# A change to a kernel

A Trainium2 kernel in raw Bass. Each change is traced through the code before it is run; then its result is given, and at the end why.

## The inputs

From the reference program:

~~~python
kernel_name = 'mk_prb_d1_jaxref_r4_e0f608'
~~~

The reference program's inputs, by name, type and shape:

~~~text
L0_attn_x: float32 [2, 2048, 512]
L0_attn_qkv_w: float32 [1536, 512]
L0_attn_qkv_norm_w: float32 [512]
L0_attn_proj_w: float32 [512, 512]
L0_attn_proj_norm_w: float32 [512]
L0_attn_norm_w: float32 [512]
L0_attn_s: float32 [16]
L0_ffn_w_gate: float32 [512, 8]
L0_ffn_w_gate_up: float32 [8, 512, 512]
L0_ffn_w_down: float32 [8, 256, 512]
L0_ffn_w_sh_gate_up: float32 [512, 2048]
L0_ffn_w_sh_down: float32 [1024, 512]
~~~

## The kernel

This version passes the check below. Parts that the changes do not touch are left out, as marked.

~~~python
from contextlib import ExitStack
import concourse.bass as bass
from concourse import mybir
ALU = mybir.AluOpType
ACT = mybir.ActivationFunctionType
AX = mybir.AxisListType
F32 = mybir.dt.float32
F16 = mybir.dt.float16
I32 = mybir.dt.int32
P = 128
DIM = 512
HEADS = 16
HD = DIM // HEADS
KT = DIM // P
# ... lines 15 to 26 left out
EXPERTS = 8
TOPK = 2
FFN = 256
FT = FFN // P
PIECES = KT + FT
# ... lines 32 to 50 left out
        q, par, last = step
# ... lines 52 to 71 left out
def build(nc, x, qkv_w, qkv_nw, proj_w, proj_nw, norm_w, s, w_gate, w_gu, w_dn, w_sgu, w_sdn, out):
    B, N, C = x.shape
    NCH = N // P
# ... lines 75 to 80 left out
    xT_dram = nc.dram_tensor("xT_dram", [NCH, P, B, 2 * KT, P], F16, kind="Internal").ap()
# ... lines 82 to 86 left out
    sgu = w_sgu.rearrange("(k p) (h g c) -> g h p k c", p=P, h=2, c=FFN)
    sdn = w_sdn.rearrange("(g f p) c -> g p f c", p=P, f=FT)
    flat = [w.rearrange(f"{d} -> ({d})").rearrange("(p f) -> p f", p=P)
            for w, d in ((w_gu, "e k c"), (w_dn, "e k c"), (w_sgu, "k c"), (w_sdn, "k c"))]
    PART = [w.shape[1] // NCH for w in flat]
    START = [sum(PART[:i]) for i in range(5)]
    setup_ctx = ExitStack()
    with ExitStack() as kept:
        def sb(ctx, name, shape, dt=F32):
            return ctx.enter_context(nc.sbuf_tensor(name, shape, dt))
        setup_sems = []
        def sem(ctx, name):
            s_ = ctx.enter_context(nc.semaphore(name))
            if ctx is setup_ctx:
                setup_sems.append(s_)
            return s_
        ident = sb(kept, "ident", [P, P])
        ones = sb(kept, "ones", [P, P])
        logits = sb(kept, "logits", [P, B, NCH, E])
        wmax = sb(kept, "wmax", [P, 4, NCH])
# ... lines 107 to 111 left out
        wscale = sb(kept, "wscale", [P, 4])
# ... lines 113 to 116 left out
        raw = sb(kept, "raw", [P, 2, PIECES, DIM])
        GROUPS = w_sdn.shape[0] // FFN
        WG = sb(kept, "WG", [P, GROUPS + EXPERTS, KT, 2, 2 * FFN], F16)
        WD = sb(kept, "WD", [P, GROUPS + EXPERTS, FT, 2, DIM], F16)
        x16 = sb(kept, "x16", [P, 2, B, 2 * KT, P], F16)
        work = sb(kept, "work", [P, 2 * START[4]])
        wraw = work[:].rearrange("p (i c) -> p i c", i=2)
        def part(a, b, dt=F32):
            return work[:, a * DIM:b * DIM] if dt == F32 else work[:, a * DIM:b * DIM].bitcast(dt)
        sg = part(0, 1).rearrange("p (f t) -> p f t", f=FT)
        actv = part(1, 3).rearrange("p (s f t) -> p s f t", s=2, f=FT)
        ah = part(3, 4, F16).rearrange("p (s f t) -> p s f t", s=2, f=FT)
        al = part(4, 5, F16).rearrange("p (s f t) -> p s f t", s=2, f=FT)
        ys_unit = part(5, 7).rearrange("p (u c) -> p u c", u=B)
        xh_more = part(7, 9, F16).rearrange("p (r k t) -> p r k t", r=2, t=P)
        rooms = [WG[:].rearrange("p g k s c -> p (g k s c)"), WD[:].rearrange("p g k s c -> p (g k s c)")]
        taken = [0, 0]
        def lent(ctx, name, shape, dt=F32, among=(0, 1)):
# ... lines 135 to 137 left out
            for i in among:
                if taken[i] + halves <= rooms[i].shape[1]:
                    part = rooms[i][0:shape[0], taken[i]:taken[i] + halves]
                    taken[i] += (halves + 15) // 16 * 16
                    part = part if dt == F16 else part.bitcast(dt)
                    dims = "abcdefg"[:len(shape) - 1]
                    return part if len(dims) == 1 else part.rearrange(
# ... lines 145 to 147 left out
        gu_fulls = [sem(kept, f"gu_full_{half}") for half in range(2)]
        UNIT = {x: [sem(kept, f"{x}_{half}") for half in range(2)]
                for x in "sg_ready act_ready ah_ready al_ready".split()}
        x1_out = [sem(kept, f"x1_out{i}") for i in range(2)]
        high = sem(kept, "high")
        split = sem(kept, "split")
        raw_in = [sem(kept, f"raw_in{i}") for i in range(2)]
        sc = kept.enter_context(nc.psum_tensor("sc", [P, 4, DIM], F32))
# ... lines 156 to 184 left out
        hn = raw[:, 0, 0:B]
# ... lines 186 to 196 left out
        names = ("xhigh_ready xlow_ready wmax_ready stats_ready stats_seen mv_ready ve_ready sd_ready rstd_ready xn_ready rve_ready hv_ready hv2_ready hsd_ready "
                 "r_ready r2_ready kscale_ready hn_ready hh_ready hl_ready q_ready k_ready v_ready qlam_ready "
                 "sp_passed o_full logits_ready kvm_ready kS_ready ss1_ready z1_ready sq1_ready g1a_ready "
                 "g1_ready on_ready ss2_ready z2_ready sq2_ready g2a_ready g2_ready on3_ready yh_ready yl_ready "
                 "x1_ready decayed rv_ready oT_ready "
                 "scale_chain top_ready turned_ready spread_ready all_ready wscale_ready scales_ready")
        S = {n: sem(attn, n) for n in names.split()}
        with setup_ctx as c:
# ... lines 205 to 233 left out
            rows = sc
# ... lines 235 to 269 left out
            def _(sp):
# ... lines 271 to 282 left out
                load_group(sp, {"raw": raw, "raw_in": raw_in, "sgu": sgu, "sdn": sdn}, 1)
            @block.scalar
            def _(act):
                with nc.allow_non_contiguous_dma(reason="small vectors laid out as columns"):
                    act.dma_start(s_b[:], s.rearrange("(a h) -> a h", a=1).to_broadcast([P, HEADS])).then_inc(s_in, 16)
                    for dst, src in ((qnw_b, qkv_nw), (nw_b, norm_w), (pnw_b, proj_nw)):
                        act.dma_start(dst[:], src.rearrange("(a h) -> a h", a=1).to_broadcast([P, DIM])).then_inc(nw_in, 16)
# ... lines 290 to 293 left out
                act.activation(lamT[:], nsp[:], ACT.Exp, scale=float(P))
                act.activation(lamrev[:], nsb[:], ACT.Exp, scale=col[:, 0:1])
                for g in range(KT):
                    ins = act.activation(lamq[:, g, :], trow[:], ACT.Exp, scale=nsp[:, g:g + 1])
                ins.then_inc(lam_ready, 1)
                for i, h in enumerate(mask_heads()):
                    act.activation(mask[:, i, :], diff[:], ACT.Exp, scale=nsb[:, h:h + 1]).then_inc(exp_ready, 1)
                act.wait_ge(S["ve_ready"], 1)
                act.activation(sd[:, 0], ve[:, 0], ACT.Sqrt, scale=X_SCALE ** -2).then_inc(S["sd_ready"], 1)
                act.wait_ge(S["hv2_ready"], 1)
                act.activation(hsd[:, 0], hv2[:, 0], ACT.Sqrt).then_inc(S["hsd_ready"], 1)
                for i in range(1, WPARTS - 1):
                    part = slice(i * KT + KT // 2, (i + 1) * KT)
                    act.wait_ge(in_w[i], 16)
                    act.activation(low[:, part], wnat[:, part], ACT.Abs, accum_out=asum[:, i + 2:i + 3]
                                   ).then_inc(sums_ready, 1)
                for u in range(B):
                    act.wait_ge(S["hn_ready"], u + 1)
                    act.activation(hs[:, u, 0], hn[:, u], ACT.Copy).then_inc(S["hh_ready"], 1)
                act.wait_ge(in_w[3], 16)
                act.activation(low[:, QT:], wnat[:, QT:], ACT.Abs, accum_out=asum[:, SUMS:]).then_inc(psum_ready, 1)
                for u in range(B):
                    act.wait_ge(S["xn_ready"], u + 1)
                    act.activation(xs[:, u, 0], xn[:, 0, u], ACT.Copy).then_inc(S["xhigh_ready"], 1)
                for t in range(TILES):
                    act.wait_ge(rows_full, t + 1)
                    act.activation(turned(t), rows[:, t % ROWS].rearrange("p (k c) -> p k c", k=KT), ACT.Copy
# ... lines 321 to 351 left out
            def _(v):
# ... lines 353 to 357 left out
                def abs_sum(i, part):
                    v.tensor_reduce(asum[:, i:i + 1], part, AX.XY, ALU.add, apply_absolute_value=True
# ... lines 360 to 374 left out
                v.sem_inc(S["stats_seen"], 1)
# ... lines 376 to 416 left out
                def ternary(i):
                    q = quant[:, 1:2] if i == WPARTS - 1 else quant[:, 0:1]
                    for a in range(i * KT, (i + 1) * KT, KT // 2):
                        part = slice(a, a + KT // 2)
                        v.tensor_scalar(low[:, part], wnat[:, part], q, -0.5, ALU.mult, ALU.is_lt)
                        v.tensor_scalar(above[:, part], wnat[:, part], q, 0.5, ALU.mult, ALU.is_gt).then_inc(tern_ready, 1)
# ... lines 423 to 488 left out
def load_group(sp, k, g):
    raw, done = k["raw"][:, g % 2], k["raw_in"][g % 2]
    for h in range(2):
        sp.dma_start(raw[:, 0:KT, h * FFN:(h + 1) * FFN], k["sgu"][g, h]).then_inc(done, 16)
    sp.dma_start(raw[:, KT:], k["sdn"][g]).then_inc(done, 16)
def gate_up(pe, gu, x, w, parts=range(2 * FT)):
    for part in parts:
        h, f = part // FT, part % FT
        for kk in range(KT):
            for a, b in PASSES:
                ins = pe.matmul(gu[:, h, f * 2 * P:(f + 1) * 2 * P].rearrange("p (u t) -> p u t", u=2),
                                w[:, kk, b, part * P:(part + 1) * P], x[:, :, a * KT + kk, :],
                                start=(kk == 0 and (a, b) == PASSES[0]),
                                stop=(kk == KT - 1 and (a, b) == PASSES[-1]))
    return ins
def wait_apart(eng, sem, value, passed):
    eng.wait_ge(sem, value)
    eng.sem_inc(passed, 1)
def mask_heads():
    return [HPT * g + 2 * s + jj for s in range(2) for jj in range(2) for g in range(KT)]
def attention(nc, ctx, sb, sem, k):
    ident, logits = k["ident"], k["logits"]
    qkvT, projT, wg16, mask, lamq, lamrev, lamT = (k[x] for x in "qkvT projT wg16 mask lamq lamrev lamT".split())
    nw_b, pnw_b, hw_b, alpha, state = (k[x] for x in "nw_b pnw_b hw_b alpha state".split())
    ident16, ounit, ounit2, xl, xl_in = (k[x] for x in "ident16 ounit ounit2 xl xl_in".split())
    x_steps, x1_steps, xs_steps, NCH, B = k["x_steps"], k["x1_steps"], k["xs_steps"], k["NCH"], k["B"]
    wmax, xT_dram = k["wmax"], k["xT_dram"]
    wtop, wall, wexp, wrec, wscale, esq, gate_inv, up_inv, out_inv = (
        k[x] for x in "wtop wall wexp wrec wscale esq gate_inv up_inv out_inv".split())
    WG, WD, raw, raw_in, sc, x_ins, gu_fulls, high, split = (
        k[x] for x in "WG WD raw raw_in sc x_ins gu_fulls high split".split())
    xn, xs, x16, hn, hs, hT, stats, mv, ve, sd, rstd, rve, hv, hv2, hsd, hT_in, xT_in, S = (
        k[x] for x in "xn xs x16 hn hs hT stats mv ve sd rstd rve hv hv2 hsd hT_in xT_in S".split())
    GROUPS = k["GROUPS"]
    flat, PART, START, wraw, wraw_in = (k[x] for x in "flat PART START wraw wraw_in".split())
    x1, x1_out, UNIT = k["x1_last"], k["x1_out"], k["UNIT"]
    sg, actv, ah, al = (k[x] for x in "sg actv ah al".split())
    assert B == 2 and NCH % 2 == 0 and KT == 4
    with ExitStack() as c:
        T2 = B * P
        xr = sb(c, "xr", [P, B, DIM])
        qT = sb(c, "qT", [P, 2, KT, T2])
        kT = sb(c, "kT", [P, 2, KT, T2])
        qlam = sb(c, "qlam", [P, 2, KT, T2])
        vS = sb(c, "vS", [P, 2, B, DIM])
        probs = sb(c, "probs", [P, B, 2, 2, KT, P])
        oT = sb(c, "oT", [P, B, KT, P])
        kS = sb(c, "kS", [P, B, DIM])
        kvm = sb(c, "kvm", [P, B, KT, P])
        on = sb(c, "on", [P, B, DIM])
        on3 = sb(c, "on3", [P, B, DIM])
# ... lines 540 to 545 stand in the diff
        r2m = sb(c, "r2m", [P, 2, B])
        rc = sb(c, "rc", [P, 2, B])
        rv = sb(c, "rv", [P, 2, B])
        kscale = sb(c, "kscale", [P, 2, B, HEADS])
        ss1 = sb(c, "ss1", [P, B])
        z1 = sb(c, "z1", [P, B])
        sq1 = sb(c, "sq1", [P, B])
        g1a = sb(c, "g1a", [P, B])
        g1 = sb(c, "g1", [P, B])
        ss2 = sb(c, "ss2", [P, B])
        z2 = sb(c, "z2", [P, B])
        sq2 = sb(c, "sq2", [P, B])
        g2a = sb(c, "g2a", [P, B])
        g2 = sb(c, "g2", [P, B])
        ring = [c.enter_context(nc.psum_tensor(f"ring{i}", [P, DIM], F32)) for i in range(Ring.BANKS)]
        o_ps = c.enter_context(nc.psum_tensor("o_ps", [P, DIM], F32))
# ... lines 562 to 567 stand in the diff
        sc_free = [sem(c, f"sc_free{i}") for i in range(2)]
        state_ready = [sem(c, f"state_ready{i}") for i in range(B)]
        block = c.enter_context(nc.Block())
        def run_steps(eng, prologue, step):
            prologue()
            step(0, 0, True, True)
            step(0, 1, True, True)
            with eng.Fori(1, NCH // 2 - 1) as q:
                step(q, 0, True, True)
                step(q, 1, True, True)
            step(NCH // 2 - 1, 0, True, False)
            step(NCH // 2 - 1, 1, False, False)
        def after(q, par):
            return (q, 1) if par == 0 else (q + 1, 0)
        READ = {"rt": "logits_ready", "q": "q_ready", "k": "k_ready", "v": "v_ready",
                "kTr": "kS_ready", "kv": "kvm_ready", "ot": "oT_ready", "proj": "x1_ready"}
# ... lines 584 to 599 left out
        def _(sp):
# ... lines 601 to 604 left out
            def load_xr(q, par):
                n = 2 * q + par
                sp.dma_start(xr[:], x_steps[n] if isinstance(n, int) else x_steps[bass.ds(n, 1)][0]
                             ).then_inc(xr_in, 16)
# ... lines 609 to 615 left out
            def turn_x(q, par):
# ... lines 617 to 620 left out
                for u in range(B):
                    wait_apart(sp, S["xlow_ready"], 2 * n + u + 1, S["sp_passed"])
                    sp.dma_start_transpose(x16[:, par, u], xs[:, u].rearrange("p a c -> p (a c)")).then_inc(xT_in[u], 16)
# ... lines 624 to 628 left out
            def store_x1(u, q, par):
                n = 2 * q + par
                sp.wait_ge(S["x1_ready"], 2 * n + u + 1)
                dst = x1_steps[n] if isinstance(n, int) else x1_steps[bass.ds(n, 1)][0]
                sp.dma_start(dst[:, u], x1[:, u]).then_inc(x1_out[u], 16)
            def load_weights(q, par):
                n = 2 * q + par
                for w, size, a in zip(flat, PART, START):
                    sp.dma_start(wraw[:, par, a:a + size], w[:, bass.ds(n * size, size)]).then_inc(wraw_in[par], 16)
            def store_xT(q, par):
                n = 2 * q + par
                for u in range(B):
                    sp.wait_ge(xT_in[u], 16 * (n + 1))
                sp.dma_start(xT_dram[n] if isinstance(n, int) else xT_dram[bass.ds(n, 1)][0], x16[:, par]
                             ).then_inc(xT_out[par], 16)
            def turn_y(u, q, par):
# ... lines 645 to 650 stand in the diff
                turn_x(0, 0)
                store_xs(0, 0)
                store_xT(0, 0)
                turn_h(0, 1)
            def step(q, par, front, norm):
                n = 2 * q + par
                if norm:
                    sp.wait_ge(S["xn_ready"], 2 * n + 2)
                    load_xl(q + 1, par)
                if front:
                    turn_x(*after(q, par))
                    store_xs(*after(q, par))
# ... lines 663 to 682 stand in the diff
                if norm:
                    turn_h(q + 1, par)
                store_x1(1, q, par)
            run_steps(sp, prologue, step)
            sp.wait_ge(xs_out, 16 * NCH)
            for par in range(2):
                sp.wait_ge(xT_out[par], 16 * (NCH // 2))
        @block.tensor
        def _(pe):
            def router(q, par, st):
                n = 2 * q + par
                for u in range(B):
                    pe.wait_ge(xT_in[u], 16 * (n + 1))
                bank, done = fill(pe, "rt", st)
                for u in range(B):
                    both = slice(2 * u * EXPERTS, 2 * (u + 1) * EXPERTS)
                    for kk in range(KT):
                        pe.matmul(bank[:, both], x16[:, par, u, kk, :], wg16[:, kk].rearrange("p b e -> p (b e)"),
                                  start=(kk == 0), stop=False, skip_group_check=True)
                    for kk in range(KT):
                        ins = pe.matmul(bank[:, 2 * u * EXPERTS:(2 * u + 1) * EXPERTS], x16[:, par, u, KT + kk, :],
# ... lines 704 to 725 left out
            def scores(u, q, par):
# ... lines 727 to 732 left out
                for g in range(KT):
                    for j in range(HPT):
                        rows = slice(HD * j, HD * j + HD)
                        ins = pe.matmul(sc[:, j, g * P:(g + 1) * P], kT[rows, par, g, u * P:(u + 1) * P],
                                        qT[rows, par, g, u * P:(u + 1) * P], start=True, stop=True)
                ins.then_inc(sc_full, 1)
            def k_turn(u, q, par, st):
                bank, done = fill(pe, f"kTr{u}", st)
                for g in range(KT):
                    ins = pe.transpose(bank[:, g * P:(g + 1) * P], kT[:, par, g, u * P:(u + 1) * P], ident[:])
                ins.then_inc(done, 1)
            def outputs(u, q, par, st):
# ... lines 745 to 749 left out
                for g in range(KT):
                    pe.matmul(bank[:, g * P:(g + 1) * P], state[:, u, g, :], qlam[:, par, g, u * P:(u + 1) * P],
# ... lines 752 to 762 left out
            def o_back(u, q, par):
# ... lines 764 to 768 left out
                ins.then_inc(S["o_full"], 1)
# ... lines 770 to 781 left out
            def turn_maxima():
                pe.wait_ge(S["top_ready"], 1)
                pe.wait_ge(S["on_ready"], 2 * NCH - 2)
# ... lines 785 to 804 left out
            def step(q, par, front, norm):
                st = (q, par, not front)
                nxt = after(q, par)
                if front:
# ... lines 809 to 811 left out
                if front:
# ... lines 813 to 816 left out
                if front:
                    outer(0, q, par, st)
                outputs(1, q, par, st)
                if front:
                    project("q0", *nxt, st)
                o_back(1, q, par)
                if front:
                    project("q1", *nxt, st)
                    project("k0", *nxt, st)
                    router(*nxt, st)
                    project("k1", *nxt, st)
                    project("v0", *nxt, st)
                    if not norm:
                        turn_maxima()
                    scores(0, *nxt)
                else:
                    pe.wait_ge(split, KT)
                    pe.wait_ge(x_ins[0][0], 16)
                    gate_up(pe, sc[:, 0:2], x16[:, 0], WG[:, 0]).then_inc(gu_fulls[0], 1)
                proj(0, q, par, st)
                if front:
                    outer(1, q, par, st)
# ... lines 839 to 848 stand in the diff
                n = 2 * q + par
                act.wait_ge(S["ve_ready"], n + 1)
                act.activation(sd[:, par], ve[:, par], ACT.Sqrt, scale=X_SCALE ** -2).then_inc(S["sd_ready"], 1)
                act.wait_ge(S["hv2_ready"], n + 1)
                act.activation(hsd[:, par], hv2[:, par], ACT.Sqrt).then_inc(S["hsd_ready"], 1)
            def x_high(q, par):
                n = 2 * q + par
                act.wait_ge(xs_out, 16 * n)
                for u in range(B):
                    act.wait_ge(S["xn_ready"], 2 * n + u + 1)
                    act.wait_ge(xT_in[u], 16 * n)
                    act.activation(xs[:, u, 0], xn[:, par, u], ACT.Copy).then_inc(S["xhigh_ready"], 1)
            def h_high(u, q, par):
                n = 2 * q + par
                act.wait_ge(S["hn_ready"], 2 * n + u + 1)
                act.wait_ge(hT_in[u], 16 * n)
                act.activation(hs[:, u, 0], hn[:, u], ACT.Copy).then_inc(S["hh_ready"], 1)
            def take(name, q, par, st):
# ... lines 867 to 869 left out
                if name[0] == "v":
                    act.wait_ge(S["rv_ready"], n + 1)
                    act.activation(vS[:, par, i, :], bank[:], ACT.Copy, scale=rv[:, par, i:i + 1]
# ... lines 873 to 875 left out
                if name[0] == "q":
                    if not isinstance(n, int) or n > 1:
                        act.wait_ge(S["qlam_ready"], n - 1)
                    act.activation(qT[:, par, 2 * i:2 * i + 2, :], source, ACT.Copy, scale=Q_SCALE
                                   ).then_inc(S["q_ready"], 1)
                else:
                    act.activation(kT[:, par, 2 * i:2 * i + 2, :], source, ACT.Copy, scale=Q_SCALE
                                   ).then_inc(S["k_ready"], 1)
            def take_oT(u, q, par, st):
                bank = filled(act, f"ot{u}", st)
                act.activation(oT[:, u], bank[:].rearrange("p (g t) -> p g t", g=KT), ACT.Copy
                               ).then_inc(S["oT_ready"], 1)
            def take_kv(u, q, par, st):
# ... lines 889 to 891 left out
                for j in range(HPT):
                    own = slice(HD * j, HD * j + HD)
                    ins = act.activation(kvm[own, u, :, own], bank[own, 0:P].rearrange("p (g e) -> p g e", g=KT),
                                         ACT.Copy)
                ins.then_inc(S["kvm_ready"], 1)
            def o_square(u, q, par):
                n = 2 * q + par
                act.wait_ge(S["o_full"], 2 * n + u + 1)
                act.activation(junk[:, 0], o_ps[:], ACT.Square, accum_out=ss1[:, u:u + 1]).then_inc(S["ss1_ready"], 1)
            def o_root(u, q, par):
                n = 2 * q + par
                act.wait_ge(S["z1_ready"], 2 * n + u + 1)
                act.activation(sq1[:, u:u + 1], z1[:, u:u + 1], ACT.Sqrt).then_inc(S["sq1_ready"], 1)
            def on_squares(u, q, par):
                n = 2 * q + par
                act.wait_ge(S["on_ready"], 2 * n + u + 1)
                act.activation(junk[:, 1 + u], on[:, u], ACT.Square, accum_out=ss2[:, u:u + 1]).then_inc(S["ss2_ready"], 1)
            def on_root(u, q, par):
                n = 2 * q + par
                act.wait_ge(S["z2_ready"], 2 * n + u + 1)
                act.activation(sq2[:, u:u + 1], z2[:, u:u + 1], ACT.Sqrt).then_inc(S["sq2_ready"], 1)
            def y_high(u, q, par):
                n = 2 * q + par
                act.wait_ge(S["on3_ready"], 2 * n + u + 1)
# ... lines 916 to 925 stand in the diff
                act.wait_ge(S["wscale_ready"], 1)
                act.wait_ge(S["xlow_ready"], 2 * NCH)
                act.wait_ge(S["hn_ready"], 2 * NCH)
                high_group(0, range(PIECES))
                take_oT(0, q, par, st)
                o_square(0, q, par)
                o_root(0, q, par)
                take_oT(1, q, par, st)
                high_group(1, range(0, 1))
                o_square(1, q, par)
                high_group(1, range(1, 2))
                o_root(1, q, par)
                y_high(0, q, par)
                high_group(1, range(2, 4))
                on_squares(0, q, par)
# ... lines 941 to 956 stand in the diff
                for name in ("q0", "q1", "k0", "k1"):
                    take(name, 0, 0, None)
                for name in ("v0", "v1"):
                    take(name, 0, 0, None)
                for u in range(B):
                    h_high(u, 0, 1)
            def step(q, par, front, norm):
                st = (q, par, not front)
                nxt = after(q, par)
                if not front:
                    last_step(q, par)
                    return
                x_high(*nxt)
                take_oT(0, q, par, st)
                o_square(0, q, par)
# ... lines 972 to 982 left out
                if norm:
# ... lines 984 to 990 left out
                if norm:
                    h_high(0, q + 1, par)
                take("v1", *nxt, st)
                if norm:
# ... lines 995 to 997 left out
        def _(v):
# ... lines 999 to 1001 left out
            def norm_stats(q, par):
                n = 2 * q + par
                v.wait_ge(S["stats_ready"], 2 * n + 2)
                v.sem_inc(S["stats_seen"], 1)
# ... lines 1006 to 1016 left out
            def norm(q, par):
# ... lines 1018 to 1044 left out
            def take_logits(q, par, st):
                n = 2 * q + par
                bank = filled(v, "rt", st)
                dst = logits[:, :, n, :] if isinstance(n, int) else logits[:, :, bass.ds(n, 1), :][:, :, 0, :]
                parts = bank[:, 0:2 * B * EXPERTS].rearrange("p (u b e) -> p u e b", u=B, b=2)
                v.tensor_reduce(dst, parts, AX.X, ALU.add).then_inc(S["logits_ready"], 1)
# ... lines 1051 to 1063 left out
            def top_maxima():
                v.wait_ge(S["wmax_ready"], NCH)
# ... lines 1066 to 1070 left out
                                ).then_inc(S["spread_ready"], 1)
            def weight_scales():
                v.wait_ge(S["all_ready"], 1)
                linked(v.tensor_scalar(wall[:], o_ps[:, P:P + 4], 1e-12, None, ALU.max))
                linked(exponent_floor(v, wexp[:], wall[:]))
                linked(v.reciprocal(wrec[:], wexp[:]))
                v.tensor_scalar(wscale[:], wrec[:], W_POW, None, ALU.mult).then_inc(S["wscale_ready"], 1)
                gu, dn = wexp[:].rearrange("p (s m) -> p m s", s=2)[:, 0], wexp[:].rearrange("p (s m) -> p m s", s=2)[:, 1]
                v.tensor_scalar(gate_inv[:], gu, 1.0 / (W_POW * X_SCALE), None, ALU.mult)
                v.tensor_scalar(up_inv[:], wrec[:].rearrange("p (s m) -> p m s", s=2)[:, 0],
                                2.0 ** -5 / (W_POW * X_SCALE), None, ALU.mult)
                linked(v.tensor_tensor(esq[:], gu, gu, ALU.mult))
                v.scalar_tensor_tensor(out=out_inv[:], in0=esq[:], scalar=2.0 ** 5 / W_POW, in1=dn,
                                       op0=ALU.mult, op1=ALU.mult).then_inc(S["scales_ready"], 1)
            def low_group(g, some):
# ... lines 1086 to 1092 stand in the diff
                v.wait_ge(S["kscale_ready"], n + 1)
                v.wait_ge(sc_full, 2 * n + u + 1)
                for pair in range(2):
                    v.scalar_tensor_tensor(out=probs[:, u, pair].rearrange("p j g t -> p j (g t)"),
                                           in0=sc[:, 2 * pair:2 * pair + 2],
                                           scalar=r[:, par, u:u + 1],
                                           in1=mask[:, 8 * pair:8 * pair + 8].rearrange("p (j g) t -> p j (g t)", j=2),
                                           op0=ALU.mult, op1=ALU.mult).then_inc(sc_free[pair], 1)
            def scaled_k(u, q, par, st):
                bank = filled(v, f"kTr{u}", st)
                v.tensor_tensor(kS[:, u].rearrange("p (h d) -> p h d", d=HD),
                                bank[:].rearrange("p (h d) -> p h d", d=HD),
                                kscale[:, par, u, :, None].to_broadcast([P, HEADS, HD]), ALU.mult
                                ).then_inc(S["kS_ready"], 1)
            def o_mean(u, q, par):
# ... lines 1108 to 1142 left out
            def residual(u, q, par, st):
# ... lines 1144 to 1149 left out
                v.scalar_tensor_tensor(out=x1[:, u], in0=bank[:], scalar=g2[:, c1], in1=xr[:, u],
                                       op0=ALU.mult, op1=ALU.add).then_inc(S["x1_ready"], 1)
            def prologue():
# ... lines 1153 to 1156 left out
                norm(0, 1)
# ... lines 1158 to 1163 left out
            def last_step(q, par):
# ... lines 1165 to 1167 left out
                low_group(0, range(0, 3))
                o_mean(0, q, par)
                low_group(0, range(3, 4))
                normed(0, q, par)
                low_group(0, range(4, PIECES))
                o_mean(1, q, par)
                normed(1, q, par)
                y_low(0, q, par)
                low_group(1, range(0, 2))
                y_low(1, q, par)
                low_group(1, range(2, PIECES))
                for u in range(B):
                    second_norm(u, q, par)
                for u in range(B):
                    second_factor(u, q, par)
                v.wait_ge(UNIT["sg_ready"][0], 1)
                v.scalar_tensor_tensor(out=actv[:, 0], in0=sc[:, 1].rearrange("p (f t) -> p f t", f=FT),
# ... lines 1185 to 1194 stand in the diff
                    return
                st = (q, par, not front)
                nxt = after(q, par)
                scaled_k(0, q, par, st)
                decayed_scores(1, q, par)
                o_mean(0, q, par)
                scaled_k(1, q, par, st)
                normed(0, q, par)
                if has_norm:
                    row_stats(0, q + 1, par)
                    row_stats(1, q + 1, par)
                weight_maxima(*nxt, (1, 2, 3))
                o_mean(1, q, par)
                if has_norm:
                    norm_stats(q + 1, par)
# ... lines 1210 to 1218 left out
                if has_norm:
                    norm_factors(q + 1, par)
                    norm(q + 1, par)
# ... lines 1222 to 1234 left out
        def _(pool):
# ... lines 1236 to 1248 left out
            def decayed_q(q, par):
                n = 2 * q + par
                pool.wait_ge(S["q_ready"], 2 * n + 2)
                pool.tensor_tensor(qlam[:, par].rearrange("p g (u t) -> p g u t", u=B),
                                   qT[:, par].rearrange("p g (u t) -> p g u t", u=B),
# ... lines 1254 to 1275 left out
            def step(q, par, front, norm):
                if front:
# ... lines 1278 to 1280 left out
                if front:
                    decay(1, q, par)
                weighted(1, q, par)
                if front:
                    update(0, q, par)
                if norm:
                    weighted_h(q + 1, par)
                if front:
# ... lines 1289 to 1291 left out
def experts(nc, sb, sem, k):
    ident, ones, logits, ginv = k["ident"], k["ones"], k["logits"], k["ginv"]
    x1_steps, out_steps, xT_dram, xs_dram, y_dram, slot_dram = (
        k[x] for x in "x1_steps out_steps xT_dram xs_dram y_dram slot_dram".split())
    w_gu, w_dn, w_sgu, w_sdn, NCH, B = (k[x] for x in "w_gu w_dn w_sgu w_sdn NCH B".split())
    GROUPS, WG, WD, xT, x_ins, gu_fulls, high, split = (
        k[x] for x in "GROUPS WG WD x16 x_ins gu_fulls high split".split())
    HALF = NCH // 2
    TT = B * NCH
    UNITS = SLOT_TILES + AHEAD
    raw, raw_in = k["raw"], k["raw_in"]
    sg, actv, ah, al, ys_unit, UNIT, x1_out = (k[x] for x in "sg actv ah al ys_unit UNIT x1_out".split())
    wscale, gate_inv, up_inv, out_inv = k["wscale"], k["gate_inv"], k["up_inv"], k["out_inv"]
    sgu, sdn = k["sgu"], k["sdn"]
    rgu = w_gu.rearrange("e (k p) c -> e p k c", p=P)
    rdn = w_dn.rearrange("e (f p) c -> e p f c", p=P)
    with ExitStack() as c:
# ... lines 1309 to 1317 left out
        xg = [raw[:, b, i].bitcast(F16) for b, i in ((0, 0), (0, 1), (0, 2), (0, 3), (1, 2), (1, 3))]
        xg_in = [sem(c, f"xg_in{i}") for i in range(XG)]
        XH = 6
        xh = [raw[:, b, i].bitcast(F16).rearrange("p (k t) -> p k t", t=P) for b, i in ((0, 4), (0, 5))]
        xh += [k["xh_more"][:, i] for i in range(2)]
        xh += [raw[:, 1, i].bitcast(F16).rearrange("p (k t) -> p k t", t=P) for i in (4, 5)]
        EARLY = 4
        turned = [sem(c, f"turned{i}") for i in range(XH)]
        sc = k["sc"]
        gu_whole = [sc[:, 0:2], sc[:, 2:4]]
        gu_half = [sc[:, 0], sc[:, 2]]
# ... lines 1329 to 1339 left out
        def expert_of(pe, r):
            e = pe.value_load(unit_e[0:1, r:r + 1], min_val=GROUPS, max_val=GROUPS + EXPERTS - 1)
# ... lines 1342 to 1370 left out
        def shared(half):
# ... lines 1372 to 1374 left out
            S = {x: sem(c, f"{x}_{half}") for x in names.split()} | {x: UNIT[x][half] for x in UNIT}
            S["gu_full"] = gu_fulls[half]
# ... lines 1377 to 1379 left out
            if half == 0:
                room = WG[:, GROUPS + EXPERTS - 5:].rearrange("p g k s c -> p (g k s c)").bitcast(F32)
# ... lines 1382 to 1416 left out
            else:
                gidx = sb(c, f"gidx_{half}", [P, B, 2 * TOPK], I32)
                room = raw[:].rearrange("p b i c -> p (b i) c")
                gy = room[:, 0:2 * B * TOPK].rearrange("p (u i) c -> p u i c", u=B)
                x1o = room[:, 2 * B * TOPK:2 * B * TOPK + 2 * B].rearrange("p (s u) c -> p s u c", s=2)
                yo = WG[:, GROUPS].rearrange("p k s c -> p (k s c)")[:, 0:2 * B * DIM].bitcast(F32).rearrange(
                    "p (u c) -> p u c", u=B)
                S |= {x: sem(c, x) for x in "gidx_ready half_added gy_added oldsum_ready old_ready".split()}
# ... lines 1425 to 1435 left out
            def unit(q, par, g):
                return GROUPS * (2 * q + par) + g
            def early(q, par):
                return isinstance(q, int) and 2 * q + par < 2
            def pieces(g, late_only):
                if late_only:
                    late = g - GROUPS // 2
                    return range(late * PIECES // 2, (late + 1) * PIECES // 2) if late >= 0 else ()
                more = PIECES - GROUPS
                return range(g + min(g, more), g + 1 + min(g + 1, more))
            def sync(sp):
# ... lines 1447 to 1452 left out
                def raw_routed(q, par):
                    e = 2 * q + par
                    wait_apart(sp, split, PIECES * (e + GROUPS - 1), passed)
                    sp.dma_start(raw[:, par, 0:KT], at_step(rgu, e)).then_inc(raw_in[par], 16)
                    sp.dma_start(raw[:, par, KT:], at_step(rdn, e)).then_inc(raw_in[par], 16)
                    sp.sem_inc(raw_in[par], 16)
                if half == 0:
                    for u in range(B):
                        sp.wait_ge(x1_out[u], 16 * NCH)
# ... lines 1462 to 1465 left out
                def step(q, par, first, last):
# ... lines 1467 to 1489 left out
                    for u in range(B):
                        sp.wait_ge(S["y_read"], B * n + u + 1)
                        dst = at_step(x1_steps if half == 0 else out_steps, n + n0)
                        sp.dma_start(dst[:, u], ys[:, u]).then_inc(y_out[u], 16)
# ... lines 1494 to 1500 left out
            def tensor(pe):
                def step(q, par, first, last):
                    n = 2 * q + par
                    for g in range(GROUPS):
                        i = unit(q, par, g)
                        if not (last and g == GROUPS - 1) and not (half == 0 and first and g == 0):
                            g1 = (g + 1) % GROUPS
# ... lines 1508 to 1510 left out
                            elif half == 0 and first:
                                pe.wait_ge(split, PIECES * (g1 + 1))
                            if not (first and g == 0):
                                pe.wait_ge(S["act_ready"], i)
                            gate_up(pe, gu[g1 % 2], xT[:, p1], WG[:, g1]).then_inc(S["gu_full"], 1)
                        pe.wait_ge(S["al_ready"], i + 1)
                        for u in range(B):
                            if g == 0 and not first:
                                pe.wait_ge(S["y_read"], B * (n - 1) + u + 1)
                            elif g == 0 and half == 1:
                                pe.wait_ge(rows_read, SLOT_TILES)
                            rows = slice(u * P, (u + 1) * P)
                            ins = down(pe, yp[u], (ah[:, g % 2, :, rows], al[:, g % 2, :, rows]), WD[:, g],
                                       g == 0, g == GROUPS - 1)
                            if g == GROUPS - 1:
                                ins.then_inc(S["y_full"], 1)
                        if half == 0 and isinstance(i, int) and i == GROUPS:
                            pe.wait_ge(sel_ready, 1)
                            pe.wait_ge(const_ready, 1)
                            flat = R["sel"].rearrange("p t e -> p (t e)")
                            pe.matmul(rp[:, 0, :], R["earlier"], flat, start=True, stop=True)
                            pe.matmul(rp[:, 1, :], ones[:], flat, start=True, stop=True).then_inc(counts_ready, 1)
                run_steps(pe, step)
                if half == 0:
                    pe.wait_ge(turned[0], 16)
                    pe.wait_ge(split, PIECES * (GROUPS + EXPERTS))
                    pe.wait_ge(S["act_ready"], GROUPS * HALF - 1)
                    first_experts.extend(expert_of(pe, r) for r in range(2))
                    gate_up_rows(pe, gu_half, 0, slot_rows(0), WG[:, first_experts[0]], range(3 * KT)
                                 ).then_inc(rows_full, 1)
            def scalar(act):
                def high_part(place, b, i, gu_scale, dn_scale):
                    dst = WG[:, place, i, 0, :] if i < KT else WD[:, place, i - KT, 0, :]
                    act.activation(dst, raw[:, b, i], ACT.Copy, scale=gu_scale if i < KT else dn_scale).then_inc(high, 1)
                def high_routed(q, par, i):
                    e = 2 * q + par
                    place = e + GROUPS
                    if i == 0:
                        act.wait_ge(raw_in[par], 48 * (q + 1 + GROUPS // 2))
                    if isinstance(e, int):
                        high_part(place, par, i, wscale[:, 0:1], wscale[:, 1:2])
                        return
                    dst = WG[:, bass.ds(place, 1), i, 0, :] if i < KT else WD[:, bass.ds(place, 1), i - KT, 0, :]
                    act.activation(dst, raw[:, par:par + 1, i], ACT.Copy,
                                   scale=wscale[:, 0:1] if i < KT else wscale[:, 1:2]).then_inc(high, 1)
                if half == 0:
                    act.wait_ge(shifted_ready, 1)
                    act.activation(R["pexp"], R["shifted"], ACT.Exp, scale=ginv[:, 0:1]).then_inc(pexp_ready, 1)
                def step(q, par, first, last):
                    for g in range(GROUPS):
                        i = unit(q, par, g)
                        if not (half == 0 and first and g == 0):
                            act.wait_ge(S["gu_full"], i + 1)
                            act.activation(sg[:], gu[g % 2][:, 0].rearrange("p (f t) -> p f t", f=FT), ACT.Silu,
                                           scale=gate_inv[:, 1:2]).then_inc(S["sg_ready"], 1)
                            act.wait_ge(S["act_ready"], i + 1)
                            act.activation(ah[:, g % 2], actv[:, g % 2], ACT.Copy).then_inc(S["ah_ready"], 1)
# ... lines 1568 to 1571 left out
            def vector(v):
# ... lines 1573 to 1577 left out
                def low_part(place, b, i, gu_scale, dn_scale):
                    w = WG[:, place, i] if i < KT else WD[:, place, i - KT]
                    v.scalar_tensor_tensor(out=w[:, 1, :], in0=raw[:, b, i], scalar=gu_scale if i < KT else dn_scale,
                                           in1=w[:, 0, :], op0=ALU.mult, op1=ALU.subtract).then_inc(split, 1)
                def low_group(g):
                    for i in range(PIECES):
                        v.wait_ge(high, PIECES * g + i + 1)
                        low_part(g, g % 2, i, wscale[:, 2:3], wscale[:, 3:4])
                def low_routed(q, par, i):
                    e = 2 * q + par
                    v.wait_ge(high, PIECES * (e + GROUPS) + i + 1)
                    if isinstance(e, int):
                        low_part(e + GROUPS, par, i, wscale[:, 0:1], wscale[:, 1:2])
                        return
                    at_e = bass.ds(e + GROUPS, 1)
                    w = (WG[:, at_e, i, :, :] if i < KT else WD[:, at_e, i - KT, :, :])
                    v.scalar_tensor_tensor(out=w[:, 0, 1, :], in0=raw[:, par, i],
                                           scalar=wscale[:, 0:1] if i < KT else wscale[:, 1:2],
                                           in1=w[:, 0, 0, :], op0=ALU.mult, op1=ALU.subtract).then_inc(split, 1)
# ... lines 1597 to 1636 left out
                    link(v.tensor_tensor(R["before"], R["lower"],
                                         R["tiles"][:, None, :].to_broadcast([P, EXPERTS, EXPERTS]), ALU.mult))
# ... lines 1639 to 1653 left out
                def unit_experts():
# ... lines 1655 to 1658 left out
                    v.tensor_scalar(unit_e[:], R["unitf"], float(EXPERTS - 1), float(GROUPS), ALU.min, ALU.add)
                if half == 0:
# ... lines 1661 to 1663 left out
                    low_group(3)
# ... lines 1665 to 1690 left out
                def step(q, par, first, last):
# ... lines 1692 to 1694 left out
                    for g in range(GROUPS):
# ... lines 1696 to 1707 left out
                        if half == 1 and g == GROUPS - 1:
# ... lines 1709 to 1712 left out
                        if half == 0 and isinstance(i, int) and i < 2 * GROUPS:
# ... lines 1714 to 1718 left out
            def gpsimd(pool):
                if half == 0:
# ... lines 1721 to 1732 left out
                    pool.iota(payload[:, :, :, 0], [[0, TOPK], [NCH * P, B], [P, NCH]], base=0, channel_multiplier=1
# ... lines 1734 to 1736 left out
                    for kk in range(TOPK):
                        for t in range(TT):
                            if t % SENDS == 0:
                                pool.wait_ge(S["gu_full"], 2 * GROUPS + (kk * TT + t) // SENDS)
# ... lines 1741 to 1743 left out
                    pool.wait_ge(split, PIECES * (GROUPS + EXPERTS - 1))
                    pool.wait_ge(slot_in, 16)
                    for r in range(EARLY + XG):
                        if r == EARLY:
                            pool.wait_ge(split, PIECES * (GROUPS + EXPERTS))
# ... lines 1749 to 1774 left out
        def routed():
            cw = sb(c, "cw", [P, 2])
            sg = k["part"](0, 1).rearrange("p (s c) -> p s c", s=2)
            actv = k["part"](1, 2).rearrange("p (s c) -> p s c", s=2)
            ah, al = (k["part"](i, i + 1, F16)[:, 0:2 * FT * P].rearrange("p (s f t) -> p s f t", s=2, f=FT)
                      for i in (3, 4))
            ysb = raw[:, 1, 0:2]
# ... lines 1782 to 1784 left out
            S = {x: sem(c, "r_" + x) for x in names.split()}
# ... lines 1786 to 1815 left out
            def tensor(pe):
                def tile(r, own, nxt):
                    par, last = r % 2, r == SLOT_TILES - 1
                    if not last:
# ... lines 1820 to 1822 left out
                        gate_up_rows(pe, gu, 1 - par, slot_rows(r + 1), WG[:, nxt], FIRST)
# ... lines 1824 to 1827 left out
                    if not last:
                        gate_up_rows(pe, gu, 1 - par, slot_rows(r + 1), WG[:, nxt], REST).then_inc(S["gu_full"], 1)
                    else:
                        pe.wait_ge(x_ins[1][0], 16)
                        gate_up(pe, gu_whole[0], xT[:, 0], WG[:, 0], (0,))
# ... lines 1833 to 1835 left out
                    elif r == 0:
# ... lines 1837 to 1839 left out
                    if last:
                        gate_up(pe, gu_whole[0], xT[:, 0], WG[:, 0], (1, 2, 3)).then_inc(gu_fulls[1], 1)
# ... lines 1842 to 1845 left out
            def scalar(act):
                def y_evac(q, par):
# ... lines 1848 to 1850 left out
                    act.activation(ysb[:, par], yp[par][:], ACT.Copy, scale=out_inv[:, 0:1]).then_inc(S["y_ready"], 1)
                def step(q, par, first):
                    r = 2 * q + par
                    act.wait_ge(S["gu_full"], r + 1)
                    act.activation(sg[:, par], gu[par][:, 0:FFN], ACT.Silu, scale=gate_inv[:, 0:1]
# ... lines 1856 to 1859 left out
                    act.activation(ah[:, par], at[par][:], ACT.Copy).then_inc(S["ah_ready"], 1)
                run_steps(act, step)
                y_evac(SLOT_TILES // 2, 0)
            def vector(v):
# ... lines 1864 to 1870 left out
                def step(q, par, first):
# ... lines 1872 to 1874 left out
                    v.scalar_tensor_tensor(out=actv[:, par], in0=gu[par][:, FFN:2 * FFN], scalar=cw[:, par:par + 1],
# ... lines 1876 to 1922 left out
~~~

## The check

Each version is built for the chip and then run in the instruction-level simulator with its race detector on. The run must end, and the outputs must be finite and agree with the reference within bounds. A version can fail by a data race, a semaphore race, a deadlock, NaN or inf, wrong values, a read of memory that it has not written, or a refusal by the build. The simulator fills memory that was never written with NaN and refuses most reads of bytes that still belong to an earlier tile.

## Change 1, to the kernel above

~~~diff
--- before.py
+++ after.py
@@ -540,6 +540,8 @@
         ys = sb(c, "ys", [P, B, 2, DIM], F16)
         yT = sb(c, "yT", [P, B, 2 * KT, P], F16)
         wspread = sb(c, "wspread", [4, P])
+        idle = [t[:, 0].rearrange("p g t -> p (g t)").rearrange("p (i c) -> p i c", c=DIM) for t in (kT, qT, qlam)]
+        third = [part[:, i] for part in idle for i in range(2)]
         junk = sb(c, "junk", [P, 1 + B, DIM], F16)
         r = sb(c, "r", [P, 2, B])
         r2 = sb(c, "r2", [P, 2, B])
@@ -562,6 +564,7 @@
         full = [sem(c, f"ring_full{i}") for i in range(Ring.BANKS)]
         xr_in = sem(c, "xr_in")
         xs_out = sem(c, "xs_out")
+        third_in = sem(c, "third_in")
         xT_out = [sem(c, f"xT_out{i}") for i in range(2)]
         yT_in = [sem(c, f"yT_in{i}") for i in range(B)]
         sc_full = sem(c, "sc_full")
@@ -645,6 +648,14 @@
                 n = 2 * q + par
                 wait_apart(sp, S["yl_ready"], 2 * n + u + 1, S["sp_passed"])
                 sp.dma_start_transpose(yT[:, u], ys[:, u].rearrange("p a c -> p (a c)")).then_inc(yT_in[u], 16)
+            def load_third():
+                sp.wait_ge(S["o_full"], 2 * NCH - 2)
+                for i in range(KT // 2):
+                    for h in range(2):
+                        sp.dma_start(idle[i][:, :, h * FFN:(h + 1) * FFN], k["sgu"][2, h][:, 2 * i:2 * i + 2]
+                                     ).then_inc(third_in, 16)
+                sp.dma_start(idle[2], k["sdn"][2]).then_inc(third_in, 16)
+                sp.sem_inc(raw_in[0], 48)
             def prologue():
                 for done_sem in k["setup_sems"]:
                     sp.sem_clear(done_sem)
@@ -663,20 +674,21 @@
                 if norm:
                     sp.wait_ge(S["wmax_ready"], n + 1)
                     load_weights(q + 1, par)
-                elif front:
+                sp.wait_ge(S["x1_ready"], 2 * n)
+                load_xr(q, par)
+                if not front:
+                    load_third()
+                for u in range(B):
+                    turn_y(u, q, par)
+                if front and not norm:
                     sp.wait_ge(S["hl_ready"], 2 * NCH)
                     load_group(sp, k, 0)
                     sp.wait_ge(S["logits_ready"], NCH - 1)
                     sp.wait_ge(xT_out[0], 16 * (NCH // 2))
                     sp.dma_start(x16[:, 0], xT_dram[0]).then_inc(x_ins[0][0], 16)
-                sp.wait_ge(S["x1_ready"], 2 * n)
-                load_xr(q, par)
-                for u in range(B):
-                    turn_y(u, q, par)
                 if not front:
-                    for g in range(2, GROUPS):
-                        sp.wait_ge(split, PIECES * (g - 1))
-                        load_group(sp, k, g)
+                    sp.wait_ge(split, PIECES * 2)
+                    load_group(sp, k, 3)
                 store_x1(0, q, par)
                 if front:
                     store_xT(*after(q, par))
@@ -839,10 +851,12 @@
                     project("v1", *nxt, st)
                     if not norm:
                         spread_maxima()
+                else:
+                    pe.wait_ge(split, PIECES + KT)
+                    gate_up(pe, sc[:, 2:4], x16[:, 0], WG[:, 1], (0, 1))
                 proj(1, q, par, st)
             run_steps(pe, prologue, step)
-            pe.wait_ge(split, PIECES + KT)
-            gate_up(pe, sc[:, 2:4], x16[:, 0], WG[:, 1]).then_inc(gu_fulls[0], 1)
+            gate_up(pe, sc[:, 2:4], x16[:, 0], WG[:, 1], (2, 3)).then_inc(gu_fulls[0], 1)
         @block.scalar
         def _(act):
             def norm_roots(q, par):
@@ -916,10 +930,10 @@
                 act.wait_ge(yT_in[u], 16 * n)
                 act.activation(ys[:, u, 0], on3[:, u], ACT.Copy).then_inc(S["yh_ready"], 1)
             def high_group(g, some):
-                act.wait_ge(raw_in[g % 2], 48 * (g // 2 + 1))
+                act.wait_ge(*((third_in, 80) if g == 2 else (raw_in[g % 2], 48 * (g // 2 + 1))))
                 for i in some:
                     dst = WG[:, g, i, 0, :] if i < KT else WD[:, g, i - KT, 0, :]
-                    act.activation(dst, raw[:, g % 2, i], ACT.Copy, scale=wscale[:, 2:3] if i < KT else wscale[:, 3:4]
+                    act.activation(dst, third[i] if g == 2 else raw[:, g % 2, i], ACT.Copy, scale=wscale[:, 2:3] if i < KT else wscale[:, 3:4]
                                    ).then_inc(high, 1)
             def last_step(q, par):
                 st = (q, par, True)
@@ -941,16 +955,17 @@
                 y_high(1, q, par)
                 on_squares(1, q, par)
                 high_group(1, range(4, PIECES))
+                high_group(2, range(0, 2))
                 on_root(0, q, par)
                 on_root(1, q, par)
                 act.wait_ge(gu_fulls[0], 1)
                 act.wait_ge(S["scales_ready"], 1)
                 act.activation(sg[:], sc[:, 0].rearrange("p (f t) -> p f t", f=FT), ACT.Silu,
                                scale=gate_inv[:, 1:2]).then_inc(UNIT["sg_ready"][0], 1)
-                high_group(2, range(0, 2))
+                high_group(2, range(2, 3))
                 act.wait_ge(UNIT["act_ready"][0], 1)
                 act.activation(ah[:, 0], actv[:, 0], ACT.Copy).then_inc(UNIT["ah_ready"][0], 1)
-                high_group(2, range(2, PIECES))
+                high_group(2, range(3, PIECES))
                 high_group(3, range(PIECES))
             def prologue():
                 norm_roots(0, 1)
@@ -1086,7 +1101,7 @@
                 for i in some:
                     v.wait_ge(high, PIECES * g + i + 1)
                     w, s_ = (WG[:, g, i], wscale[:, 2:3]) if i < KT else (WD[:, g, i - KT], wscale[:, 3:4])
-                    v.scalar_tensor_tensor(out=w[:, 1, :], in0=raw[:, g % 2, i], scalar=s_, in1=w[:, 0, :],
+                    v.scalar_tensor_tensor(out=w[:, 1, :], in0=third[i] if g == 2 else raw[:, g % 2, i], scalar=s_, in1=w[:, 0, :],
                                            op0=ALU.mult, op1=ALU.subtract).then_inc(split, 1)
             def decayed_scores(u, q, par):
                 n = 2 * q + par
@@ -1185,10 +1200,12 @@
                                        scalar=up_inv[:, 1:2], in1=sg[:], op0=ALU.mult, op1=ALU.mult
                                        ).then_inc(UNIT["act_ready"][0], 1)
                 residual(0, q, par, st)
+                low_group(2, range(0, 1))
                 v.wait_ge(UNIT["ah_ready"][0], 1)
                 v.tensor_tensor(al[:, 0], actv[:, 0], ah[:, 0], ALU.subtract).then_inc(UNIT["al_ready"][0], 1)
+                low_group(2, range(1, 3))
                 residual(1, q, par, st)
-                low_group(2, range(PIECES))
+                low_group(2, range(3, PIECES))
             def step(q, par, front, has_norm):
                 if not front:
                     last_step(q, par)
~~~

### Trace

1. The hunks, in order.
 - Allocation: `idle` views parity 0 of `kT`, `qT`, `qlam`; `third` lists six 512-column pieces. New semaphore `third_in`.
 - `load_third`: waits on `o_full`, five DMAs into `idle`, then `sp.sem_inc(raw_in[0], 48)`.
 - SP step: `load_xr` and `turn_y` now precede `load_group(sp, k, 0)`; `load_third` runs in the last step; only group 3 is loaded after `split`.
 - PE: group 1's `gate_up` into `sc[:, 2:4]` is split into parts (0, 1) before `proj(1)` and (2, 3) after.
 - ACT: `high_group` for g == 2 waits `third_in` 80 and reads `third`; its pieces move earlier.
 - DVE: `low_group` reads `third` for g == 2; pieces 0 to 2 are issued earlier.

2. Shapes. `kT[:, 0]` is [128, 4, 256], 1024 fp32 columns, viewed as [128, 2, 512]. Three buffers of two give six pieces, and PIECES = 4 + 2 = 6. For i = 0 and 1 the destination `idle[i][:, :, h * FFN:(h + 1) * FFN]` is [128, 2, 256], and `k["sgu"][2, h][:, 2 * i:2 * i + 2]` is [128, 2, 256]. `sdn[2]` is [128, 2, 512]. Pieces 0 to 3 receive both halves of weight rows, 4 and 5 the down weights. All fp32 SBUF; no new storage.

3. Does `third_in` reach 80 exactly? Four gate/up DMAs plus one down DMA give 5 × 16 = 80. Only these increment it, so the wait needs them all. This closes.

4. Are the parity-0 buffers free? The last step is n = NCH-1, parity 1, so parity 0 belongs last to n = NCH-2. `o_back` increments `o_full` once per u; after n = NCH-2 it stands at 2(NCH-1) = 2·NCH-2, the awaited value. The second `o_back` follows `outputs(1, q, par, st)`, which reads `qlam[:, par]`. The Trainium skill's tensor engine page says that MATMULs start and complete in program order, so earlier PE reads have finished. Pool reads `qT` in `decayed_q` to make the `qlam` that `outputs` consumes; the wait for it in `outputs` is in left-out lines, as is the call of `k_turn`. The printed `outer(1, ...)` comes later, but its body is also left out; by name it takes `kS` and `vS`. No printed later access touches parity 0: projections with front in that step go to `nxt`, parity 1. No fault is shown here.

5. PE split. Parts 0 and 1 give h = 0, bank `sc[:, 2]`; parts 2 and 3 give h = 1, bank `sc[:, 3]`. Within a bank, f = 0 and f = 1 open and finish one after the other, as in the whole call; `proj(1)` between them uses another accumulation bank. `pe.wait_ge(split, PIECES + KT)` means 10. DVE reaches 10 in `low_group(1, range(2, PIECES))`, issued before either residual, so it does not need `proj(1)`. The last `decayed_scores` reads of `sc` precede those on DVE. No cycle here.

6. ACT and DVE interleave. Counts of `high` for group 2 run 13 to 18. ACT issues pieces 0 and 1 before `sg`, piece 2 after it, the rest after `ah`. DVE's `low_group(2, range(0, 1))` needs 13, already issued before `sg`; `low_group(2, range(1, 3))` needs 15, issued before ACT's `ah`, for which DVE has already signalled `act_ready`. There is no circular wait.

7. SP order in the last step. `load_third` needs only step NCH-2. Then `turn_y` needs `yl_ready`, produced without group 3. Then `split` 12 needs groups 0 and 1, both loaded. `load_group(sp, k, 3)` reuses `raw[:, 1]` after that. This closes, with no deadlock.

8. Now `raw_in[0]`. What increments it? `load_group(sp, k, 0)` gives three DMA increments of 16. The new `sp.sem_inc(raw_in[0], 48)` gives 48 at once from the SP sequencer. Routed loading gives 16 + 16 + 16. The total suits `high_routed`: q = 0, par 0 waits 48 × (0 + 1 + 2) = 144 = 48 + 48 + 48. So the added 48 stands in for the former group 2 load.

9. Is the substitute ordered after group 0's wait? That wait is `high_group(0, range(PIECES))`, now `raw_in[0] >= 48 * (0 // 2 + 1)` = 48. Before the change, group 2's load was behind `sp.wait_ge(split, PIECES * (g - 1))` with g = 2, hence split >= 6: all group 0 pieces had been split, so ACT had passed its 48 wait. That wait has been removed from the path of the 48.

10. Follow SP from group 0's load. In step n = NCH-2: `load_group(sp, k, 0)` issues three DMAs; then waits on `logits_ready` and `xT_out[0]`, the `x16` load, and the stores behind `x1_ready`. In the last step: `x1_ready >= 2n`, `load_xr`, `load_third` with `o_full >= 2·NCH-2`, five DMA issues, then the increment. None of these waits names `raw_in[0]`, `high` or `split`, and none needs a result of group 0: `x1_ready` 2·NCH-2 and `o_full` 2·NCH-2 are both products of step NCH-2, while `high_group(0, ...)` runs in ACT's `last_step`. Some store lines in SP's step are unprinted context, but the diff prints the whole of SP's last-step prefix.

11. Does issuing the DMAs earlier on SP order them? The Trainium skill's DMA page says that SDMA engines finish independently and that only the full increment tells that data has landed; issue on the same queue is no completion order. Nothing holds SP's `sem_inc` for the three group 0 DMAs. With zero of them counted, the increment alone makes 48, and ACT's wait passes with `raw[:, 0]` not yet landed. With 16 or 32 counted, 64 or 80 also passes.

12. Could the third load's completion supply the order? `load_third` does not wait on `third_in` before incrementing. ACT reaches the 48 wait after `wscale_ready`, `xlow_ready` and `hn_ready`, none of which covers those DMAs either. So one wait can be met by two unordered sources; the stale read of `raw[:, 0]` is its consequence.

13. Remaining places. `raw_routed(0, 0)` waits split >= 6 × 3 = 18, so its increments come after both. `raw_in[1]` keeps 48 for group 1 and 48 for group 3. Moving group 0 after `turn_y` leaves its `hl_ready` protection of `hn` in place. These close.

14. Weighing: shapes, buffer reuse and cycles show no fault. The ordering fault on `raw_in[0]` holds in the dependency graph whatever the actual timing; stale data occurs only if the DMAs are late. The forecast is a semaphore race at ACT's wait for group 0, the bare 48 from SP being able to satisfy it in place of the three loads.

Verdict before the run: it fails with a semaphore race (chance of passing: 14 in 100).

### Result

The version failed with a semaphore race.

~~~text
SemaphoreRace: SP (I-936) increments semaphore 118:raw_in0 from 48 to 96 and is not ordered after Activation (I-3239)'s wait for it >= 48, which can be met by SP (I-915) (incremented it to 16), SP (I-916) (incremented it to 32), SP (I-917) (incremented it to 48) and also by this update: on hardware the wait may pass after either.
~~~

## Trying a fix

Steps 9 to 12 found it: SP (I-936) is `sp.sem_inc(raw_in[0], 48)`, taking semaphore 118 from 48 to 96; I-915 to I-917 are group 0's three loads; Activation (I-3239) waits for 48. The increment must follow that wait, as it does behind `split` 12.

~~~diff
--- before.py
+++ after.py
@@ -656,5 +656,4 @@
                                      ).then_inc(third_in, 16)
                 sp.dma_start(idle[2], k["sdn"][2]).then_inc(third_in, 16)
-                sp.sem_inc(raw_in[0], 48)
             def prologue():
                 for done_sem in k["setup_sems"]:
@@ -689,4 +688,5 @@
                 if not front:
                     sp.wait_ge(split, PIECES * 2)
+                    sp.sem_inc(raw_in[0], 48)
                     load_group(sp, k, 3)
                 store_x1(0, q, par)
~~~

`split` 12 implies that DVE saw `high` from group 0, which ACT signals after its wait for 48, so the moved increment is ordered. The count before routed loading stays 96, and group 2 waits on `third_in`, so nothing needs the increment earlier and no wait is added. The early group 2 loads stay. The remaining risk is a hidden data race on `idle`, whose parity-0 readers rest partly on left-out lines, or a later fault in the moved pieces. Chance of passing: 86 in 100.

The patched version passed the check.

The pass confirms that the moved increment closes the race and that the early group 2 loads stand; the patched version was not run on a chip. It is a cure: behind `split` 12 the 48 follows ACT's wait, with no wait added and no overlap given up. "The increment must follow that wait" is too strong: following the three loads' own increments would also do.

## Why change 1 failed

For a wait for at least a count, an increment that the wait did not count is safe when it is ordered after the wait, or after the increments that the wait counted. The message applies this rule. Before the change, `sp.wait_ge(split, PIECES * (g - 1))` gave the first order. On a chip, stale `raw[:, 0]` could be read if the DMAs were late (not run).

The trace in hindsight. The forecast was right. Steps 8 to 12 decided it: the substitute 48, the lost `split` >= 6 ordering, and a wait that either source can meet. Step 10 has one slip, "Some store lines in SP's step are unprinted context": every line of SP's `step` is printed, and only bodies of helpers such as `store_xs` are left out. The chain from group 0's load to the increment is unaffected.

Step 4 rested partly on left-out lines (`outer`, the call of `k_turn`), and step 5 on the left-out bank choice of `proj` and the left-out place of `decayed_scores`. The patched version keeps `idle`, `third` and the `gate_up` split, so in the simulator those doubts close.

To carry over. When a bare semaphore increment replaces a load's completions to keep later wait totals valid, check that, for every earlier wait on that semaphore which it could satisfy, it is still ordered after the wait or after the increments that the wait counts, above all where the load's own guarding wait was removed.
